# A change to a kernel

A Trainium2 kernel in raw Bass. Each change is traced through the code before it is run; then its result is given, and at the end why.

## The inputs

The reference program's inputs, by name, type and shape:

~~~text
x: float32 [2, 512, 512]
ctx_768: float32 [2, 8192, 384]
L0_xattn_Wq: float32 [512, 512]
L0_xattn_bq: float32 [512]
L0_xattn_Wk: float32 [384, 512]
L0_xattn_bk: float32 [512]
L0_xattn_Wv: float32 [384, 512]
L0_xattn_bv: float32 [512]
L0_xattn_W1: float32 [512, 1024]
L0_xattn_b1: float32 [1024]
L0_xattn_W2: float32 [1024, 512]
L0_xattn_b2: float32 [512]
L0_attn_ln1_g: float32 [512]
L0_attn_ln1_b: float32 [512]
L0_attn_ln2_g: float32 [512]
L0_attn_ln2_b: float32 [512]
L0_attn_rms_w: float32 [512]
L0_attn_in_proj_w: float32 [512, 1024]
L0_attn_conv_w: float32 [512, 4]
L0_attn_conv_b: float32 [512]
L0_attn_x_proj_w: float32 [512, 96]
L0_attn_dt_proj_w: float32 [64, 512]
L0_attn_dt_proj_b: float32 [512]
L0_attn_A_log: float32 [512, 16]
L0_attn_D_param: float32 [512]
L0_attn_out_proj_w: float32 [512, 512]
L0_attn_ffn_w1: float32 [512, 2048]
L0_attn_ffn_b1: float32 [2048]
L0_attn_ffn_w2: float32 [2048, 512]
L0_attn_ffn_b2: float32 [512]
L0_ffn_W_fc: float32 [2048, 512]
L0_ffn_b_fc: float32 [2048]
L0_ffn_A_fc: float32 [16, 512]
L0_ffn_B_fc: float32 [2048, 16]
L0_ffn_W_proj: float32 [512, 2048]
L0_ffn_b_proj: float32 [512]
L0_ffn_A_proj: float32 [16, 2048]
L0_ffn_B_proj: float32 [512, 16]
~~~

## The kernel

This version passes the check below. Parts that the changes do not touch are left out, as marked.

~~~python
from contextlib import ExitStack
import numpy as np
import concourse.bass as bass
from concourse import mybir
P = 128
F32 = mybir.dt.float32
F32R = mybir.dt.float32r
ALU = mybir.AluOpType
ACT = mybir.ActivationFunctionType
AX = mybir.AxisListType
NB = 2
NTOK = 512
NT = NTOK // P
D = 512
KD = D // P
# ... lines 16 to 21 left out
NG = NH // HG
# ... lines 23 to 29 left out
F1 = 2 * D
F2 = 4 * D
NS = 16
RK = 64
TAPS = 4
# ... lines 35 to 113 left out
    _seen[side_bank(_x)] = _x
FREED = {x: sum(y[0] == x[0] for y in list(SIDE_POS)[:n + 1]) for x, n in SIDE_POS.items()}
S_STEP = 2
S_SLOTS = 4
S_PER = NS // S_STEP
# ... lines 119 to 129 stand in the diff
MIX_0 = S_ALL + 2
LN2_0 = MIX_0 + 1
TURN_2 = LN2_0 + NT
# ... lines 133 to 154 stand in the diff
     + stage(1, "ffn2") + stage(0, "fc") + stage(0, "lora2") + stage(0, "proj")[:3] + stage(1, "ln3_T")
     + stage(0, "proj")[3:] + stage(1, "lora1") + stage(1, "fc") + stage(1, "lora2") + stage(1, "proj"))]
UNIT_BANK, UNIT_NTH, READY_AT = {}, {}, {}
_used, _signalled = [0] * 8, [0] * 8
for _banks, _units in SEGMENTS:
    for _n, _x in enumerate(_units):
        _k = _banks[_n % len(_banks)]
        UNIT_BANK[_x], UNIT_NTH[_x] = _k, _used[_k]
        _used[_k] += 1
        if _x[1] != "ssm":
            _signalled[_k] += 1
            READY_AT[_x] = _signalled[_k]
K = 1024
def emit(nc, t_in, out):
    with ExitStack() as ctx:
        def sem(name):
            return ctx.enter_context(nc.semaphore(name))
        def sb(name, shape, dt=F32, c=ctx):
            return c.enter_context(nc.sbuf_tensor(name, shape, dt))
        q_rows = nc.dram_tensor("q_rows", (2, P, KD, NTOK), F32, kind="Internal").ap()
        o_rows = nc.dram_tensor("o_rows", (NB, P, NH * NT, HE), F32, kind="Internal").ap()
        bc_rows = nc.dram_tensor("bc_rows", (NB, 2, NS * NTOK), F32, kind="Internal").ap()
# ... lines 177 to 192 left out
        s_var = [sem(f"s_var{b}") for b in range(NB)]
        s_std = [sem(f"s_std{b}") for b in range(NB)]
        s_ready = [sem(f"s_ready{i}") for i in range(8)]
        s_free = [sem(f"s_free{i}") for i in range(8)]
        s_norm = [sem(f"s_norm{b}") for b in range(NB)]
# ... lines 198 to 202 left out
        s_oload = [sem(f"s_oload{b}") for b in range(NB)]
# ... lines 204 to 222 left out
        s_xr = [sem(f"s_xr{b}") for b in range(NB)]
        s_sb = sem("s_sb")
        s_exp = sem("s_exp")
        s_pv = sem("s_pv")
        s_sum = sem("s_sum")
        s_den = sem("s_den")
        s_w = {n: sem(f"s_w_{n}") for n in ("bv", "w1", "w2", "m1b", "in", "outp", "m2s", "m3b", "row", "lora")}
# ... lines 230 to 235 stand in the diff
        s_bcst = sem("s_bcst")
        s_bc = [sem(f"s_bc{i}") for i in range(2)]
        s_abs = sem("s_abs")
        s_ln = sem("s_ln")
        s_delta = sem("s_delta")
# ... lines 241 to 248 left out
        ps = ctx.enter_context(nc.psum_tensor("ps", [P, 8, 512], F32))
        ident = sb("ident", [P, P])
        ones = sb("ones", [P, HD])
        cols = sb("cols", [P, 96])
        stats = [sb(f"stats{b}", [P, NT, 6]) for b in range(NB)]
        mv = [sb(f"mv{b}", [P, NT, 2]) for b in range(NB)]
        std = [sb(f"std{b}", [P, NT]) for b in range(NB)]
        msq = [sb(f"msq{b}", [P, NT]) for b in range(NB)]
        negA = sb("negA", [P, KD, NS])
# ... lines 258 to 261 left out
        for n, k in (("bq", KD), ("bk", KD), ("b1", F1 // P), ("conv_w", KD * TAPS), ("conv_b", KD),
# ... lines 263 to 265 left out
        def col(n, i=0):
            return cols[:, COL[n][0] + i:COL[n][0] + i + 1]
        def bank(w):
            return ps[:, UNIT_BANK[w], :]
# ... lines 270 to 272 left out
        qs = sb("qs", [P, NH, NTOK], F32R, att)
# ... lines 274 to 284 left out
        xqT = sb("xqT", [P, KD, NTOK], c=qscope)
        QH = sb("QH", [P, KD, NTOK], F32R, qscope)
        QL = sb("QL", [P, KD, NTOK], F32R, qscope)
        qscope.close()
        pf = sb("pf", [P, P_SLOTS, HG * NTOK], c=att)
        psum = sb("psum", [P, 2, HG * NTOK], c=att)
        ot = sb("ot", [P, NTOK], c=att)
        dt_ = sb("dt_", [P, NTOK], c=att)
# ... lines 293 to 301 left out
        def place(name, at, shape, dt=F32):
            with ExitStack() as c:
                if at:
                    sb("below_" + name, [P, at], mybir.dt.uint8, c)
                return sb(name, shape, dt, c)
        def pair(name, at, shape, dt=F32):
            return [place(f"{name}{b}", at + 8 * K * b, shape, dt) for b in range(NB)]
        x_res = pair("x_res", 0, [P, NT, D])
        tn = pair("tn", 16 * K, [P, NT, D])
        dx = pair("dx", 16 * K, [P, KD, NTOK])
        tTl = pair("tTl", 16 * K, [P, KD, NTOK], F32R)
        tT = pair("tT", 32 * K, [P, KD, NTOK])
        hr = pair("hr", 32 * K, [P, NT, D])
        delta = pair("delta", 32 * K, [P, KD, NTOK])
        tTh = pair("tTh", 32 * K, [P, KD, NTOK], F32R)
        xa = pair("xa", 48 * K, [P, NT, D])
        lBf_s = place("lBf_s", 48 * K, [LRS, F2], F32R)
# ... lines 319 to 325 stand in the diff
        BC = place("BC", 128 * K, [P, 2, 2, S_STEP, NTOK])
        w_in = place("w_in", 144 * K, [P, KD, 2 * D])
        w_x = place("w_x", 160 * K, [P, KD, RK + 2 * NS])
        rden = place("rden", 162 * K - 512, [P, NH * NT])
        w_dt = place("w_dt", 162 * K, [RK, D])
        dbc = place("dbc", 164 * K, [RK + 2 * NS, NTOK])
# ... lines 332 to 337 stand in the diff
        m3b = place("m3b", 200 * K, [P, 2, D])
        row = place("row", 204 * K, [P, D])
        wA = place("wA", 96 * K, [P, KD * F2])
        qA = place("qA", 96 * K, [P, KD * F2], F32R)
        wB = [place("wB0", 80 * K, [P, KD * F2 // 2]), place("wB1", 128 * K, [P, KD * F2 // 2])]
        qB = [place("qB0", 80 * K, [P, KD * F2 // 2], F32R), place("qB1", 128 * K, [P, KD * F2 // 2], F32R)]
        lBf = place("lBf", 128 * K, [LRS, F2])
        lBp = place("lBp", 136 * K, [LRS, D])
        lAf = place("lAf", 138 * K, [P, KD, LR])
        lAp = place("lAp", 139 * K, [P, F2 // P, LR])
        hidH = place("hidH", 144 * K, [P, F2 // P, NTOK], F32R)
        hidLs = [place("hidL_a", 64 * K, [P, F2 // P // 2, NTOK], F32R),
                 place("hidL_b", 176 * K, [P, F2 // P // 2, NTOK], F32R)]
        lAp_s = place("lAp_s", 192 * K, [P, F2 // P, 3, 2, LR], F32R)
        lBp_s = place("lBp_s", 198 * K, [LRS, D], F32R)
        ranks = place("ranks", 200 * K, [LRS, NTOK], F32R)
        lAf_s = place("lAf_s", 202 * K, [P, KD, 3, 2, LR], F32R)
# ... lines 355 to 361 left out
        def barrier(eng, n):
            eng.drain().then_inc(s_bar, 1)
            eng.wait_ge(s_bar, 5 * (n + 1))
        def unit_ready(eng, w):
            eng.wait_ge(s_ready[UNIT_BANK[w]], READY_AT[w])
        def unit_free(eng, w):
            eng.wait_ge(s_free[UNIT_BANK[w]], UNIT_NTH[w] + 1)
        def unit_emptied(eng, w):
            eng.wait_ge(s_free[UNIT_BANK[w]], UNIT_NTH[w] + 2)
        def piece_loaded(eng, n):
            eng.wait_ge(s_ring[n % RING], 16 * (n // RING + 1))
        def piece_used(eng, n):
            b, p = divmod(n, PER_BATCH)
            if p < PIECES_1:
                unit_ready(eng, (b, "ffn1", PIECE * p + PIECE - 1))
            elif p < PER_BATCH - 1:
                eng.wait_ge(s_piece, b * (PIECES_1 - 1) + p - PIECES_1 + 1)
            else:
                unit_ready(eng, (b, "ffn2", NT - 1))
# ... lines 381 to 386 left out
        def side_freed(eng, x):
            eng.wait_ge({"K": s_kfree, "V": s_vfree}[x[0]], FREED[x])
        def keys_stacked(eng, g):
            eng.wait_ge(s_ks[g % NG], (g // NG + 1) * (48 * HG))
        @block.sync
        def _(sp):
            sp.dma_start(cols[:, 0:COL["eps"][0]], t_in["cols"]).then_inc(s_small, 16)
            sp.dma_start(negA[:], t_in["A_log"].rearrange("(k p) n -> p k n", p=P)).then_inc(s_small, 16)
            def load_x(b):
                sp.dma_start(xin[:], t_in["x"][b:b + 1].rearrange("b (t p) d -> p (b t) d", p=P)
                             ).then_inc(s_x, 16)
            def load_context(c, i):
                half = slice(i * CH // 2, (i + 1) * CH // 2)
                b, at = divmod(c * CH + i * (CH // 2), SEQ)
                sp.dma_start(cT[:, :, half], t_in["ctxT"][b:b + 1, :, at:at + CH // 2]
                             .rearrange("b (k p) m -> p (b k) m", p=P)).then_inc(s_ctx[i], 16)
            load_x(0)
            for name, dst in (("Wk", Wk[:]), ("Wv", Wv[:])):
                sp.dma_start(dst, t_in[name].rearrange("(k p) n -> p k n", p=P)).then_inc(s_wkv, 16)
                if name == "Wk":
                    for i in range(2):
                        load_context(0, i)
                    sp.dma_start(Wq[:], t_in["Wq"].rearrange("(k p) n -> p k n", p=P)).then_inc(s_wq, 16)
            sp.wait_ge(s_norm[0], NT)
            load_x(1)
            for g in range(NG):
                unit_emptied(sp, (0, "q", g))
# ... lines 414 to 447 left out
            for g in range(NG):
                unit_emptied(sp, (1, "q", g))
# ... lines 450 to 452 left out
            for g in range(NGT):
                more = g % NG == 1 and g // NG + 1 < NB * NCH
# ... lines 455 to 472 left out
            def load_out(b):
                sp.dma_start(oin[b][:], o_rows[b]).then_inc(s_oload[b], 16)
            def load_residual(b):
                sp.dma_start(x_res[b][:], t_in["x"][b:b + 1].rearrange("b (t p) d -> p (b t) d", p=P)
# ... lines 477 to 483 stand in the diff
            sp.dma_start(m1b[:, 0:4, :], t_in["m1b"][:, 0:4, :]).then_inc(s_w["m1b"], 16)
            sp.dma_start(w_in[:], t_in["in_proj"].rearrange("(k p) n -> p k n", p=P)).then_inc(s_w["in"], 16)
            sp.dma_start(w_x[:], t_in["x_proj"].rearrange("(k p) n -> p k n", p=P)).then_inc(s_w["m2s"], 16)
            sp.dma_start(w_dt[:], t_in["dt_proj"]).then_inc(s_w["m2s"], 16)
            load_residual(1)
            sp.dma_start(m3b[:], t_in["m3b"][:, 0:2, :]).then_inc(s_w["m3b"], 16)
            sp.dma_start(row[:].unsqueeze(1), t_in["m3b"][:, 2:3, :]).then_inc(s_w["row"], 16)
            def store_bc(b):
                unit_emptied(sp, (b, "dbc", 0))
                sp.dma_start(bc_rows[b].rearrange("a (s n) -> (a s) n", s=NS), dbc[RK:RK + 2 * NS, :]
                             ).then_inc(s_bcst, 16)
                sp.wait_ge(s_bcst, b * 16 + 16)
            def load_bc(b, q):
                n, size = b * S_PER + q, S_STEP * NTOK
# ... lines 498 to 503 left out
            def load_piece(n):
# ... lines 505 to 507 left out
                if p < PIECES_1:
                    src = t_in["ffn_w1"][:, p * PIECE * P:(p + 1) * PIECE * P]
                else:
                    src = t_in["ffn_w2"][(p - PIECES_1) * PIECE * P:(p - PIECES_1 + 1) * PIECE * P, :]
# ... lines 512 to 516 left out
            unit_ready(sp, (1, "xw2", NT - 1))
            sp.dma_start(w_out[:], t_in["out_proj"].rearrange("(k p) n -> p k n", p=P)).then_inc(s_w["outp"], 16)
# ... lines 519 to 521 left out
            unit_ready(sp, (1, "dt", KD - 1))
# ... lines 523 to 540 left out
            for name, dst in (("A_fcT", lAf), ("A_projT", lAp)):
                sp.dma_start(dst[:], t_in[name].rearrange("(k p) n -> p k n", p=P)).then_inc(s_w["lora"], 16)
            for name, dst in (("B_fcT", lBf), ("B_projT", lBp)):
                sp.dma_start(dst[:], t_in[name]).then_inc(s_w["lora"], 16)
# ... lines 545 to 553 left out
            sp.dma_start(row[:].unsqueeze(1), t_in["m3b"][:, 3:4, :]).then_inc(s_w["row"], 16)
            for b in range(NB):
                for t in range(NT):
                    sp.wait_ge(s_fin_out, b * NT + t + 1)
                    sp.dma_start(out[b, t * P:(t + 1) * P, :], x_res[b][:, t, :]).then_inc(s_out, 16)
            sp.wait_ge(s_out, NB * NT * 16)
        @block.gpsimd
        def _(pool):
            pool.memset(ident[:], 0.0).then_inc(s_ident, 1)
# ... lines 563 to 582 left out
            for run in range(RUNS):
# ... lines 584 to 588 left out
                for n in range(ADDS):
# ... lines 590 to 592 left out
                    pool.tensor_tensor(acc, before, pf[:, tile % P_SLOTS, :], ALU.add).then_inc(s_sum, 1)
# ... lines 594 to 600 left out
        def _(dve):
            dve.memset(cols[:, COL["eps"][0]:COL["eps"][0] + 1], EPS).then_inc(s_eps, 1)
            for i in range(8):
                dve.memset(stats[0][:, 0, 0:1], 0.0).then_inc(s_free[i], 1)
                dve.wait_ge(s_free[i], 1)
# ... lines 606 to 608 left out
            def link(ins):
                links[0] += 1
                ins.then_inc(s_vch, 1)
                dve.wait_ge(s_vch, links[0])
            def empties(ins, w):
                ins.then_inc(s_free[UNIT_BANK[w]], 1)
                unit_emptied(dve, w)
            roots = [0] * NB
            def spread_of(b, t, src, rms=False):
# ... lines 618 to 621 left out
                if rms:
                    link(dve.tensor_tensor(var, mean, mean, ALU.mult))
                    dve.tensor_tensor(var, variance, var, ALU.add).then_inc(s_var[b], 1)
                else:
                    dve.tensor_scalar(var, variance, 0.0, None, ALU.add).then_inc(s_var[b], 1)
# ... lines 627 to 646 left out
            def turned(b, stage, dst):
                for t in range(NT):
                    unit_ready(dve, (b, stage, t))
                    w = (b, stage, t)
                    empties(dve.tensor_copy(dst[:, :, t * P:(t + 1) * P],
                                            bank(w).rearrange("p (k n) -> p k n", k=KD)), w)
# ... lines 653 to 664 left out
            def queries(b):
                for g in range(KD):
# ... lines 667 to 673 left out
                    dve.scalar_tensor_tensor(QL[:, g, :], bank(w), col("bq", g), QH[:, g, :].bitcast(F32),
                                             ALU.add, ALU.subtract).then_inc(s_free[UNIT_BANK[w]], 1)
# ... lines 676 to 684 left out
            def empty(x):
# ... lines 686 to 699 left out
                else:
# ... lines 701 to 709 left out
                    dve.tensor_tensor(o, o, parts, ALU.add).then_inc(s_wfree, 1)
# ... lines 711 to 727 left out
            for nth, (x, pieces) in enumerate(LEAD_IN):
                if nth == 2:
                    queries(0)
                    unit_emptied(dve, (0, "q", KD - 1))
                if nth == 6:
                    turned(1, "ln_q_T", xqT)
# ... lines 734 to 745 left out
            def attended(b):
                dve.wait_ge(s_oload[b], 16)
                link(dve.reciprocal(rden[:].unsqueeze(2), oin[b][:, :, HD:HE]))
                if b == 0:
                    dve.wait_ge(s_w["bv"], 16)
                for t in range(NT):
                    o = oin[b][:].rearrange("p (h t) e -> p h t e", t=NT)[:, :, t, 0:HD]
                    r = rden[:].rearrange("p (h t) -> p h t", t=NT)[:, :, t:t + 1]
                    link(dve.tensor_tensor(tn[b][:, t, :].rearrange("p (h d) -> p h d", h=NH), o,
                                           r.broadcast_to([P, NH, HD]), ALU.mult))
                    dve.tensor_tensor(tn[b][:, t, :], tn[b][:, t, :], m1b[:, 4, :], ALU.add).then_inc(s_norm[b], 1)
            var_of = {}
            def half_norm(b, h):
                k, second = divmod(h, 2)
                if not second:
                    if k < NT:
# ... lines 762 to 768 stand in the diff
                        var_of[b, k - 1, "hr"] = spread_of(b, k - 1, hr[b], rms=True)
                else:
                    if k < NT:
                        normalise(b, k, var_of[b, k, "x"], x_res[b], xa[b])
                        var_of[b, k, "xa"] = spread_of(b, k, xa[b])
# ... lines 774 to 780 stand in the diff
                empties(dve.tensor_copy(xip[:, f, TAPS:TAPS + NTOK], bank(w)), w)
                link(dve.tensor_scalar(xc[b][:, f, :], xip[:, f, 1:1 + NTOK], col("conv_w", f * TAPS),
                                       col("conv_b", f), ALU.mult, ALU.add))
                for j in range(1, TAPS):
                    last = dve.scalar_tensor_tensor(xc[b][:, f, :], xip[:, f, 1 + j:1 + j + NTOK],
                                                    col("conv_w", f * TAPS + j), xc[b][:, f, :],
                                                    ALU.mult, ALU.add)
                    if j < TAPS - 1:
                        link(last)
                last.then_inc(s_conv, 1)
# ... lines 791 to 801 stand in the diff
                if e == 0:
                    dve.wait_ge(s_xc, b * KD + KD)
                dve.tensor_tensor(dx[b][:, e, :], delta[b][:, e, :], xc[b][:, e, :], ALU.mult
                                  ).then_inc(s_delta, 1)
            def gate(b, e):
                w = (b, "ssm", e)
                dve.wait_ge(s_ysum, b * S_ALL + S_ALL - KD + (e + 1))
                if e == 0:
                    unit_emptied(dve, (b, "xz", 2 * KD - 1))
                empties(dve.scalar_tensor_tensor(xc[b][:, e, :], xc[b][:, e, :], col("Dp", e), bank(w),
                                                 ALU.mult, ALU.add), w)
                dve.tensor_tensor(zs[b][:, e, :], zs[b][:, e, :], xc[b][:, e, :], ALU.mult).then_inc(s_y, 1)
            def mixed(b, t):
                if t < NT:
                    w = (b, "mix_out", t)
                    unit_ready(dve, w)
                    empties(dve.tensor_tensor(xa[b][:, t, :], xa[b][:, t, :], bank(w), ALU.add), w)
                    var_of[b, t, "mix"] = spread_of(b, t, xa[b])
                if t > 0:
                    if t == 1 and b == 0:
                        dve.wait_ge(s_w["m3b"], 16)
                    normalise(b, t - 1, var_of[b, t - 1, "mix"], xa[b], tn[b], m3b[:, 0, :], m3b[:, 1, :],
                              signal=s_norm[b])
            def inputs(j):
# ... lines 826 to 833 left out
                    dve.wait_ge(s_ysum, j - S_SLOTS + 1)
                dve.tensor_tensor(bx[:, j % S_SLOTS, :, :], BC[:, n % 2, 0, :, :],
                                  dx[b][:, e, :].unsqueeze(1).broadcast_to([P, S_STEP, NTOK]),
                                  ALU.mult).then_inc(s_bx, 1)
# ... lines 838 to 868 stand in the diff
                conv(0, f)
            take_dbc(0)
            for e in range(KD):
                step_sizes(0, e)
            inputs(0)
            for j in range(PAIRS):
# ... lines 875 to 878 left out
                for s in range(S_STEP):
                    last = dve.tensor_tensor_scan(bx[:, slot, s, :], dA[:, slot, s, :], bx[:, slot, s, :], 0.0,
                                                  ALU.mult, ALU.add)
# ... lines 882 to 888 left out
            def stack_lora(src, dst):
                for r in (0, 2):
                    g = slice(r * LR2, (r + 1) * LR2)
                    link(dve.tensor_copy(dst[g, :], src[g, :]))
                g = slice(LR2, 2 * LR2)
                link(dve.tensor_copy(dst[g, :], src[g, :]))
                link(dve.tensor_tensor(dst[g, :], src[g, :], dst[g, :].bitcast(F32), ALU.subtract))
            def split_lora(src, dst):
                hi, lo = dst[:, :, 0, 0, :], dst[:, :, 0, 1, :]
                link(dve.tensor_copy(hi, src[:]))
                link(dve.tensor_tensor(lo, src[:], hi.bitcast(F32), ALU.subtract))
                for r in (1, 2):
                    link(dve.tensor_copy(dst[:, :, r, :, :], dst[:, :, 0, :, :].bitcast(F32)))
            def largest(i, srcs):
# ... lines 903 to 908 left out
                link(last)
# ... lines 910 to 933 left out
            def fed(b):
                for t in range(NT):
                    w = (b, "ffn2", t)
                    unit_ready(dve, w)
                    if t == 0 and b == 0:
                        dve.wait_ge(s_w["row"], 16)
# ... lines 940 to 967 left out
            def finished(b, t):
                w = (b, "proj", t)
                unit_ready(dve, w)
                ins = dve.scalar_tensor_tensor(x_res[b][:, t, :], bank(w), qstat[:, 1, 2:3], x_res[b][:, t, :],
                                               ALU.mult, ALU.add)
                ins.then_inc(s_free[UNIT_BANK[w]], 1)
                unit_emptied(dve, w)
                dve.tensor_tensor(x_res[b][:, t, :], x_res[b][:, t, :], row[:], ALU.add).then_inc(s_fin_out, 1)
# ... lines 976 to 984 left out
            dve.wait_ge(s_w["lora"], 64)
# ... lines 986 to 1000 left out
            dve.wait_ge(s_w["row"], 32)
# ... lines 1002 to 1012 left out
        def _(act):
# ... lines 1014 to 1028 left out
            def shrink(of):
# ... lines 1030 to 1032 left out
                act.activation(al[:], dm[:], ACT.Exp, scale=SCALE).then_inc(s_alpha, 1)
            def take_side(x):
                act.wait_ge(s_side, side_count(x))
                src = ps[:, side_bank(x), :]
                if x[0] == "K":
                    if x[1] > 0:
                        keys_stacked(act, x[1] - 1)
                    act.activation(KH[:, x[2] * 512:(x[2] + 1) * 512], src, ACT.Identity,
                                   bias=col("bk", x[1] % NG)).then_inc(s_kvh, 1)
                else:
                    v = V[:, x[1] % NG, x[2] * 16:(x[2] + 1) * 16, :]
                    act.copy(v.rearrange("p m d -> p (m d)"), src).then_inc(s_vfree, 1)
            def probabilities(u):
# ... lines 1046 to 1051 left out
                act.activation(pf[:, tile % P_SLOTS, j * NTOK:(j + 1) * NTOK], ps[:, S_BANK + u % S_BANKS, :],
                               ACT.Exp, scale=SCALE).then_inc(s_exp, 1)
            def take_out(of):
                act.wait_ge(s_pv, MT * (of + 1))
                act.copy(ot[:], ps[:, O_BANK, :]).then_inc(s_ot, 1)
            def take_sums(of):
                act.wait_ge(s_den, MT // NSUM * (of + 1))
                act.copy(dt_[:], ps[:, DEN_BANK, :]).then_inc(s_dt, 1)
# ... lines 1060 to 1066 left out
            for i in range(STEPS):
# ... lines 1068 to 1071 left out
                if i % UPG == 1 and 1 <= i // UPG <= NGT:
                    take_out(i // UPG - 1)
                if i % UPG == BURST * HG + 1 and 1 <= i // UPG <= NGT:
                    take_sums(i // UPG - 1)
                for x in work_at(i):
# ... lines 1077 to 1087 stand in the diff
                    root(b, k)
                if k > 0 and not second:
                    root(b, k - 1)
            def gated(b, f):
                w = (b, "xz", KD + f)
                unit_ready(act, w)
                act.activation(zs[b][:, f, :], bank(w), ACT.Silu).then_inc(s_free[UNIT_BANK[w]], 1)
            def convolved(b, f):
                act.wait_ge(s_conv, b * KD + (f + 1))
                act.activation(xc[b][:, f, :], xc[b][:, f, :], ACT.Silu).then_inc(s_xc, 1)
            def decays(b):
                for e in range(KD):
                    w = (b, "dt", e)
                    unit_ready(act, w)
                    act.activation(dx[b][:, e, :], bank(w), ACT.Abs, bias=col("dt_b", e)).then_inc(s_abs, 1)
                for e in range(KD):
                    act.wait_ge(s_abs, b * (2 * KD) + (e + 1))
                    act.activation(dx[b][:, e, :], dx[b][:, e, :], ACT.Exp, scale=-1.0).then_inc(s_abs, 1)
            def logs(b):
                for e in range(KD):
                    act.wait_ge(s_abs, b * (2 * KD) + KD + (e + 1))
                    act.activation(dx[b][:, e, :], dx[b][:, e, :], ACT.Ln, bias=1.0).then_inc(s_ln, 1)
            def fed(b, f):
                w = (b, "ffn1", f)
                unit_ready(act, w)
                act.activation(hid(f), bank(w), ACT.Relu, bias=col("ffn_b1", f)).then_inc(s_free[UNIT_BANK[w]], 1)
            def gelu(b, f):
                w = (b, "fc", f)
                unit_ready(act, w)
                act.activation(hid(f), bank(w), ACT.Gelu, bias=col("b_fc", f), scale=qstat[:, 0, 2:3]
                               ).then_inc(s_free[UNIT_BANK[w]], 1)
# ... lines 1119 to 1143 stand in the diff
            for j in range(PAIRS):
                b, i = divmod(j, S_ALL)
                q, e = divmod(i, KD)
                if q == 0:
                    act.wait_ge(s_delta, b * KD + (e + 1))
                if j >= S_SLOTS:
                    act.wait_ge(s_scan, j - S_SLOTS + 1)
                for s in range(S_STEP):
                    n = S_STEP * q + s
# ... lines 1153 to 1158 stand in the diff
                beside(j)
            for t in range(NT):
                root(1, t)
            for f in range(F2 // P):
                fed(1, f)
# ... lines 1164 to 1172 left out
        def _(pe):
            pe.wait_ge(s_ident, 2)
            pe.wait_ge(s_small, 32)
            def turn(b, stage, src, base):
                for t in range(NT):
                    w = (b, stage, t)
                    pe.wait_ge(s_norm[b], base + t + 1)
                    unit_free(pe, w)
                    for f in range(KD):
                        last = pe.transpose(bank(w)[:, f * P:(f + 1) * P], src[:, t, f * P:(f + 1) * P],
                                            ident[:])
                    last.then_inc(s_ready[UNIT_BANK[w]], 1)
            def turned(b, stage):
                unit_emptied(pe, (b, stage, NT - 1))
            def product(w, pairs):
                unit_free(pe, w)
                for i, (lhsT, rhs) in enumerate(pairs):
                    m = lhsT.free_size()
                    last = pe.matmul(bank(w)[0:m, 0:rhs.free_size()], lhsT, rhs, start=(i == 0),
                                     stop=(i == len(pairs) - 1))
                last.then_inc(s_ready[UNIT_BANK[w]], 1)
            def fill_side(x, pieces):
                dst = ps[:, side_bank(x), :]
# ... lines 1196 to 1218 left out
            def fill(x):
                pe.wait_ge(s_wfree, work_count(x))
                dst = work_bank(x)
# ... lines 1222 to 1264 left out
            def sums(run):
# ... lines 1266 to 1269 left out
                for j in range(HG):
                    last = pe.matmul(ps[j * HD:(j + 1) * HD, DEN_BANK, :], ones[:],
                                     psum[:, run % 2, j * NTOK:(j + 1) * NTOK], start=(r == 0),
# ... lines 1273 to 1281 left out
            def queries(b):
                turn(b, "ln_q_T", xq, 0)
                turned(b, "ln_q_T")
                pe.wait_ge(s_wq, 16)
                for g in range(KD):
                    product((b, "q", g), [(Wq[:, f, g * P:(g + 1) * P], xqT[:, f, :]) for f in range(KD)])
# ... lines 1288 to 1298 left out
            for g in range(KD):
                unit_emptied(pe, (1, "q", g))
# ... lines 1301 to 1303 left out
            for i in range(STEPS):
# ... lines 1305 to 1309 left out
                for x in work_at(i):
                    if x[0] != "A":
                        fill(x)
                if i > 0 and i % (BURST * HG) == 0 and i // (BURST * HG) - 1 <= BURSTS:
                    burst(i // (BURST * HG) - 1)
# ... lines 1315 to 1326 stand in the diff
                        pe.wait_ge(s_w["w2"], 16)
                    unit_emptied(pe, (b, "xw1", F1 // P - 1))
                product((b, "xw2", t), [(xhid[:, f, t * P:(t + 1) * P], xw2[:, f, :]) for f in range(F1 // P)])
            def xz(b, m):
                if m == 0:
                    turned(b, "rms_T")
# ... lines 1333 to 1338 stand in the diff
                pe.wait_ge(s_xc, b * KD + KD)
                product((b, "dbc", 0), [(w_x[:, f, :], xc[b][:, f, :]) for f in range(KD)])
            def dt_of(b):
                unit_emptied(pe, (b, "dbc", 0))
                for e in range(KD):
                    product((b, "dt", e), [(w_dt[:, e * P:(e + 1) * P], dbc[0:RK, :])])
            def mix(b, t):
                if t == 0:
                    pe.wait_ge(s_y, b * KD + KD)
                    if b == 0:
                        pe.wait_ge(s_w["outp"], 16)
                product((b, "mix_out", t), [(zs[b][:, f, t * P:(t + 1) * P], w_out[:, f, :]) for f in range(KD)])
            def up(b, m):
                if m == 0:
                    turned(b, "ln2_T")
# ... lines 1354 to 1357 left out
                product((b, "ffn1", m), [(w[:, f, m % PIECE * P:(m % PIECE + 1) * P], tT[b][:, f, :])
                                         for f in range(KD)])
            def down(b, k):
# ... lines 1361 to 1363 left out
                unit_emptied(pe, (b, "ffn1", k))
                w = ring[n % RING][:].rearrange("p (k n) -> p k n", k=PIECE)
                for t in range(NT):
                    x = (b, "ffn2", t)
                    if k == 0:
                        unit_free(pe, x)
                    last = pe.matmul(bank(x), hid(k)[:, t * P:(t + 1) * P], w[:, k % PIECE, :], start=(k == 0),
                                     stop=(k == F2 // P - 1))
                    if k == F2 // P - 1:
                        last.then_inc(s_ready[UNIT_BANK[x]], 1)
                if k % PIECE == PIECE - 1 and k < F2 // P - 1:
                    last.then_inc(s_piece, 1)
            def y_sum(j):
                b, i = divmod(j, S_ALL)
                q, e = divmod(i, KD)
                w = (b, "ssm", e)
# ... lines 1380 to 1382 left out
                for s in range(S_STEP):
                    last = pe.matmul(bank(w), ident[:], bx[:, j % S_SLOTS, s, :], start=(q == 0 and s == 0),
                                     stop=(q == S_PER - 1 and s == S_STEP - 1))
                last.then_inc(s_ysum, 1)
            def lora_down(b, stage, a, pairs):
                w = (b, stage, 0)
                unit_free(pe, w)
                for f in range(len(pairs)):
                    if stage == "lora2":
                        pe.wait_ge(s_hsplit, b * (F2 // P) + f + 1)
                    for i, x in enumerate(pairs[f]):
                        last = pe.matmul(bank(w)[0:LRS, :], a[:, f, :, :, :].rearrange("p r a l -> p (r a l)"), x,
                                         start=(f == 0 and i == 0), stop=(f == len(pairs) - 1 and i == 1))
                last.then_inc(s_ready[UNIT_BANK[w]], 1)
            def with_lora(x, pairs, lora, before):
                unit_free(pe, x)
                for i, (lhsT, rhs) in enumerate(pairs):
                    pe.matmul(bank(x), lhsT, rhs, start=(i == 0), stop=False)
                unit_emptied(pe, before)
                pe.matmul(bank(x), lora[0], lora[1], start=False, stop=True).then_inc(s_ready[UNIT_BANK[x]], 1)
            qAv = qA[:].rearrange("p (k n) -> p k n", k=KD)
            def wide(b):
                pe.wait_ge(s_quant, 1)
                for m in range(F2 // P):
                    with_lora((b, "fc", m), [(qAv[:, f, m * P:(m + 1) * P], x[b][:, f, :])
                                             for f in range(KD) for x in (tTh, tTl)],
                              (lBf_s[:, m * P:(m + 1) * P], ranks[:]), (b, "lora1", 0))
# ... lines 1410 to 1413 left out
                with_lora((b, "proj", t), [(x[:, t * P:(t + 1) * P], proj_weights(f))
                                           for f in range(F2 // P) for x in (hidH[:, f, :], hidL(f))],
                          (ranks[:, t * P:(t + 1) * P], lBp_s[:]), (b, "lora2", 0))
            def first_lora(b):
# ... lines 1418 to 1429 stand in the diff
                    dt_of(1)
                if MIX_0 <= j < MIX_0 + NT:
                    mix(0, j - MIX_0)
                if j == TURN_2:
                    turn(0, "ln2_T", tn[0], 3 * NT)
                if FFN1_0 <= j < FFN1_0 + F2 // P:
                    up(0, j - FFN1_0)
# ... lines 1437 to 1454 stand in the diff
            for k in range(PAIRS - FFN2_0, MIX_AT):
                down(0, k)
            for t in range(NT):
                mix(1, t)
            for k in range(MIX_AT, F2 // P):
                down(0, k)
            turn(1, "ln2_T", tn[1], 3 * NT)
            for m in range(8):
                up(1, m)
            turn(0, "ln3_T", xa[0], 4 * NT)
# ... lines 1465 to 1473 left out
            turn(1, "ln3_T", xa[1], 4 * NT)
# ... lines 1475 to 1479 left out
def kernel(**inputs):
# ... lines 1481 to 1490 left out
    conv_w = arr("L0_attn_conv_w").reshape(KD, P, TAPS).transpose(1, 0, 2).reshape(P, KD * TAPS)
    data = {
# ... lines 1493 to 1495 left out
        "W1": arr("L0_xattn_W1"), "W2": arr("L0_xattn_W2"),
        "cols": _np.concatenate([columns(arr("L0_xattn_bq")), columns(arr("L0_xattn_bk")),
                                 columns(arr("L0_xattn_b1")), conv_w, columns(arr("L0_attn_conv_b")),
# ... lines 1499 to 1512 left out
    arrays, t_in = {}, {}
    for name, a in data.items():
        a = _np.ascontiguousarray(a)
        arrays[f"in_{name}"] = a
        t_in[name] = nc.dram_tensor(f"in_{name}", a.shape, _mybir.dt.from_np(a.dtype), kind="ExternalInput").ap()
# ... lines 1518 to 1521 left out
~~~

## The check

Each version is built for the chip and then run in the instruction-level simulator with its race detector on. The run must end, and the outputs must be finite and agree with the reference within bounds. A version can fail by a data race, a semaphore race, a deadlock, NaN or inf, wrong values, a read of memory that it has not written, or a refusal by the build. The simulator fills memory that was never written with NaN and refuses most reads of bytes that still belong to an earlier tile.

## Change 1, to the kernel above

~~~diff
--- before.py
+++ after.py
@@ -119,11 +119,14 @@
 S_ALL = KD * S_PER
 PAIRS = NB * S_ALL
 EXP_LEAD = 3
-NORM_1 = 2
+XW2_1 = 0
+NORM_1 = 3
+DIAG_1 = 8
 TURN_1 = NORM_1 + 2 * (NT + 1) - 1
 XZ_1 = TURN_1 + 2
-CONV_1 = XZ_1 + 1
-DBC_1 = XZ_1 + 2 * KD
+CONV_1 = XZ_1 + KD
+Z_1 = (CONV_1 + KD, CONV_1 + KD + 2, CONV_1 + KD + 2, CONV_1 + KD + 3)
+DBC_1 = CONV_1 + KD + 1
 DT_1 = DBC_1 + 2
 DELTA_1 = DT_1 + 4
 GATE_0 = S_ALL - 2
@@ -133,22 +136,25 @@
 FFN1_0 = TURN_2 + 2
 FFN2_0 = FFN1_0 + F2 // P
 MIX_AT = PAIRS - FFN2_0 + 2
+AHEAD_1 = 5
 RING = 4
 PIECE = 4
 PIECES_1 = F2 // P // PIECE
 PER_BATCH = 2 * PIECES_1
 def stage(b, name):
     n = {"ln_q_T": NT, "q": KD, "att_T": NT, "xw1": F1 // P, "xw2": NT, "rms_T": NT, "xz": 2 * KD, "dbc": 1,
-         "dt": KD, "ssm": KD, "mix_out": NT, "ln2_T": NT, "ffn1": F2 // P, "ffn2": NT, "ln3_T": NT, "lora1": 1,
+         "dt": KD, "conv": KD, "ssm": KD, "mix_out": NT, "ln2_T": NT, "ffn1": F2 // P, "ffn2": NT, "ln3_T": NT, "lora1": 1,
          "fc": F2 // P, "lora2": 1, "proj": NT}[name]
     return [(b, name, i) for i in range(n)]
 ALL_BANKS = tuple(range(8))
 LOW, HIGH = ALL_BANKS[:4], ALL_BANKS[4:]
 SEGMENTS = [
     ((2, 3, 4, 5), stage(0, "ln_q_T") + stage(0, "q") + stage(1, "ln_q_T") + stage(1, "q")),
-    (ALL_BANKS, stage(0, "att_T") + stage(0, "xw1") + stage(1, "att_T") + stage(0, "xw2") + stage(1, "xw1")
-     + stage(0, "rms_T") + stage(0, "xz") + stage(0, "dbc") + stage(0, "dt")),
-    (LOW, stage(1, "xw2") + stage(1, "rms_T") + stage(1, "xz") + stage(1, "dbc") + stage(1, "dt")
+    (ALL_BANKS, stage(0, "att_T") + stage(0, "xw1") + stage(1, "att_T") + stage(0, "xw2")
+     + stage(1, "xw1")[:AHEAD_1] + stage(0, "rms_T") + stage(0, "xz")[:6] + stage(0, "dbc") + stage(0, "xz")[6:7]
+     + stage(0, "dt") + stage(0, "xz")[7:] + stage(1, "xw1")[AHEAD_1:]),
+    (LOW, stage(1, "xw2") + stage(1, "rms_T") + stage(1, "xz")[:KD] + stage(1, "conv") + stage(1, "xz")[KD:KD + 1]
+     + stage(1, "dbc") + stage(1, "xz")[KD + 1:] + stage(1, "dt")
      + stage(0, "mix_out") + stage(0, "ln2_T") + stage(0, "ffn1") + stage(0, "ffn2")),
     (HIGH, stage(0, "ssm") + stage(1, "ssm") + stage(1, "mix_out") + stage(1, "ln2_T")),
     (HIGH + LOW, stage(1, "ffn1")[:8] + stage(0, "ln3_T") + stage(1, "ffn1")[8:] + stage(0, "lora1")
@@ -230,6 +236,8 @@
         s_ring = [sem(f"s_ring{i}") for i in range(RING)]
         s_piece = sem("s_piece")
         s_lsplit = sem("s_lsplit")
+        s_diag = sem("s_diag")
+        s_hr = sem("s_hr")
         s_row = sem("s_row")
         s_xc = sem("s_xc")
         s_conv = sem("s_conv")
@@ -319,7 +327,7 @@
         xc = [place("xc0", 64 * K, [P, KD, NTOK]), place("xc1", 80 * K, [P, KD, NTOK])]
         zs = [place("zs0", 72 * K, [P, KD, NTOK]), place("zs1", 88 * K, [P, KD, NTOK])]
         xhid = place("xhid", 80 * K, [P, F1 // P, NTOK])
-        xw1 = place("xw1", 96 * K, [P, KD, F1])
+        xw1 = place("xw1", 96 * K, [P, 2, KD, F1 // 2])
         dA = place("dA", 96 * K, [P, S_SLOTS, S_STEP, NTOK])
         oin = [place(f"oin{b}", 112 * K + b * (8 * K + 256), [P, NH * NT, HE]) for b in range(NB)]
         bx = place("bx", 112 * K, [P, S_SLOTS, S_STEP, NTOK])
@@ -332,6 +340,7 @@
         m1b = place("m1b", 166 * K, [P, 5, D])
         xip = place("xip", 176 * K - 256, [P, KD, NTOK + TAPS])
         xw2 = place("xw2", 184 * K, [P, F1 // P, D])
+        diag = place("diag", 184 * K, [P, KD * TAPS, P])
         ring = [place(f"ring{i}", (144 + 8 * i) * K, [P, 4 * 512]) for i in range(RING)]
         hids = [place("hid_a", 64 * K, [P, F2 // P // 2, NTOK]), place("hid_b", 176 * K, [P, F2 // P // 2, NTOK])]
         w_out = place("w_out", 192 * K, [P, KD, D])
@@ -477,7 +486,9 @@
                              ).then_inc(s_xr[b], 16)
             load_out(0)
             sp.dma_start(m1b[:, 4:5, :], t_in["m1b"][:, 4:5, :]).then_inc(s_w["bv"], 16)
-            sp.dma_start(xw1[:], t_in["W1"].rearrange("(k p) n -> p k n", p=P)).then_inc(s_w["w1"], 16)
+            for i in range(2):
+                sp.dma_start(xw1[:, i, :, :], t_in["W1"][:, i * F1 // 2:(i + 1) * F1 // 2]
+                             .rearrange("(k p) n -> p k n", p=P)).then_inc(s_w["w1"], 16)
             load_out(1)
             sp.dma_start(xw2[:], t_in["W2"].rearrange("(k p) n -> p k n", p=P)).then_inc(s_w["w2"], 16)
             load_residual(0)
@@ -762,7 +773,6 @@
                         w = (b, "xw2", k)
                         unit_ready(dve, w)
                         empties(dve.tensor_tensor(x_res[b][:, k, :], x_res[b][:, k, :], bank(w), ALU.add), w)
-                        link(dve.tensor_tensor(x_res[b][:, k, :], x_res[b][:, k, :], m1b[:, 0, :], ALU.add))
                         var_of[b, k, "x"] = spread_of(b, k, x_res[b])
                     if k > 0:
                         normalise(b, k - 1, var_of[b, k - 1, "xa"], xa[b], hr[b], m1b[:, 1, :], m1b[:, 2, :])
@@ -774,7 +784,16 @@
                     if k > 0:
                         normalise(b, k - 1, var_of[b, k - 1, "hr"], hr[b], tn[b], m1b[:, 3, :], rms=True,
                                   signal=s_norm[b])
-                        link(dve.tensor_tensor(xa[b][:, k - 1, :], xa[b][:, k - 1, :], hr[b][:, k - 1, :], ALU.add))
+            def with_bias(b):
+                dve.wait_ge(s_xr[b], 16)
+                for t in range(NT):
+                    last = dve.tensor_tensor(x_res[b][:, t, :], x_res[b][:, t, :], m1b[:, 0, :], ALU.add)
+                link(last)
+            def add_norm(b):
+                for t in range(NT):
+                    last = dve.tensor_tensor(xa[b][:, t, :], xa[b][:, t, :], hr[b][:, t, :], ALU.add)
+                last.then_inc(s_hr, 1)
+                dve.wait_ge(s_hr, b + 1)
             def conv(b, f):
                 w = (b, "xz", f)
                 unit_ready(dve, w)
@@ -791,11 +810,11 @@
             def take_dbc(b):
                 w = (b, "dbc", 0)
                 unit_ready(dve, w)
-                if b > 0:
-                    dve.wait_ge(s_bcst, b * 16)
                 empties(dve.tensor_copy(dbc[:], bank(w)[0:RK + 2 * NS, :]), w)
             def step_sizes(b, e):
                 w = (b, "dt", e)
+                if e == 0:
+                    unit_ready(dve, (b, "xz", 2 * KD - 1))
                 dve.wait_ge(s_ln, b * KD + (e + 1))
                 empties(dve.tensor_scalar(delta[b][:, e, :], bank(w), col("dt_b", e), 0.0, ALU.add, ALU.max), w)
                 link(dve.tensor_tensor(delta[b][:, e, :], delta[b][:, e, :], dx[b][:, e, :], ALU.add))
@@ -838,31 +857,26 @@
             def beside(j):
                 if NORM_1 <= j < NORM_1 + 2 * (NT + 1):
                     half_norm(1, j - NORM_1)
-                if j == TURN_1 + 1:
-                    turned(1, "rms_T", tT[1])
-                if CONV_1 <= j < CONV_1 + KD:
-                    conv(1, j - CONV_1)
-                if j == DBC_1 + 1:
-                    take_dbc(1)
+                if j == TURN_1:
+                    add_norm(1)
                 if DELTA_1 <= j < DELTA_1 + KD:
                     step_sizes(1, j - DELTA_1)
                 if GATE_0 <= j < GATE_0 + KD:
                     gate(0, j - GATE_0)
                 if LN2_0 <= j <= LN2_0 + NT:
                     mixed(0, j - LN2_0)
-                if j == TURN_2 + 1:
-                    turned(0, "ln2_T", tT[0])
                 if GATE_0 + S_ALL <= j:
                     gate(1, j - GATE_0 - S_ALL)
             attended(0)
             turned(0, "att_T", tT[0])
             attended(1)
             turned(1, "att_T", tT[1])
-            dve.wait_ge(s_xr[0], 16)
-            dve.wait_ge(s_xr[1], 16)
             dve.wait_ge(s_w["m1b"], 16)
+            with_bias(0)
+            with_bias(1)
             for h in range(2 * (NT + 1)):
                 half_norm(0, h)
+            add_norm(0)
             turned(0, "rms_T", tT[0])
             link(dve.memset(xip[:, :, 0:TAPS], 0.0))
             for f in range(KD):
@@ -1077,11 +1091,36 @@
                     if x[0] == "M":
                         shrink(x[1])
             barrier(act, 0)
-            def hidden(b):
-                for f in range(F1 // P):
+            def hidden(b, fs):
+                for f in fs:
                     w = (b, "xw1", f)
                     unit_ready(act, w)
                     act.activation(xhid[:, f, :], bank(w), ACT.Relu, bias=col("b1", f)).then_inc(s_free[UNIT_BANK[w]], 1)
+            def turned(b, stage, dst):
+                for t in range(NT):
+                    w = (b, stage, t)
+                    unit_ready(act, w)
+                    act.copy(dst[:, :, t * P:(t + 1) * P], bank(w).rearrange("p (k n) -> p k n", k=KD)
+                             ).then_inc(s_free[UNIT_BANK[w]], 1)
+            def diagonals(f):
+                if f == 0:
+                    unit_ready(act, (1, "xw2", NT - 1))
+                for j in range(f * TAPS, (f + 1) * TAPS):
+                    last = act.activation(diag[:, j, :], ident[:], ACT.Identity, scale=col("conv_w", j))
+                last.then_inc(s_diag, 1)
+            def inner(f):
+                w = (1, "xz", f)
+                unit_ready(act, w)
+                act.copy(xip[:, f, TAPS:TAPS + NTOK], bank(w)).then_inc(s_free[UNIT_BANK[w]], 1)
+            def take_conv(f):
+                w = (1, "conv", f)
+                unit_ready(act, w)
+                act.activation(xc[1][:, f, :], bank(w), ACT.Silu, bias=col("conv_b", f)).then_inc(s_xc, 1)
+            def take_dbc(b):
+                w = (b, "dbc", 0)
+                unit_ready(act, w)
+                act.wait_ge(s_bcst, b * 16)
+                act.copy(dbc[:], bank(w)[0:RK + 2 * NS, :]).then_inc(s_free[UNIT_BANK[w]], 1)
             def half_roots(b, h):
                 k, second = divmod(h, 2)
                 if k < NT:
@@ -1119,25 +1158,37 @@
             def beside(j):
                 if NORM_1 <= j < NORM_1 + 2 * (NT + 1):
                     half_roots(1, j - NORM_1)
+                if DIAG_1 <= j < DIAG_1 + KD:
+                    diagonals(j - DIAG_1)
+                if j == TURN_1 + 1:
+                    act.wait_ge(s_hr, NB)
+                    turned(1, "rms_T", tT[1])
+                if XZ_1 + 1 <= j < XZ_1 + 1 + KD:
+                    inner(j - XZ_1 - 1)
                 if CONV_1 + 1 <= j < CONV_1 + 1 + KD:
-                    convolved(1, j - CONV_1 - 1)
-                if XZ_1 + KD + 1 <= j < XZ_1 + KD + 1 + KD:
-                    gated(1, j - XZ_1 - KD - 1)
+                    take_conv(j - CONV_1 - 1)
+                for f in range(KD):
+                    if j == Z_1[f] + 1:
+                        gated(1, f)
+                if j == DBC_1 + 1:
+                    take_dbc(1)
                 if j == DT_1 + 1:
                     decays(1)
                 if j == DT_1 + 2:
                     logs(1)
+                if j == TURN_2 + 1:
+                    turned(0, "ln2_T", tT[0])
                 if LN2_0 <= j < LN2_0 + NT:
                     root(0, j - LN2_0)
                 if FFN1_0 + 1 <= j < FFN1_0 + 1 + F2 // P:
                     fed(0, j - FFN1_0 - 1)
-            hidden(0)
+            hidden(0, range(F1 // P))
             for h in range(2 * (NT + 1)):
                 half_roots(0, h)
-            hidden(1)
+            hidden(1, range(AHEAD_1))
             for f in range(KD):
                 convolved(0, f)
-            for f in range(KD):
+            for f in range(KD - 1):
                 gated(0, f)
             decays(0)
             logs(0)
@@ -1153,6 +1204,9 @@
                     last = act.activation(dA[:, j % S_SLOTS, s, :], delta[b][:, e, :], ACT.Exp,
                                           scale=negA[:, e, n:n + 1])
                 last.then_inc(s_dA, 1)
+                if j == 1:
+                    hidden(1, range(AHEAD_1, F1 // P))
+                    gated(0, KD - 1)
                 if j >= EXP_LEAD:
                     beside(j - EXP_LEAD)
             for j in range(PAIRS - EXP_LEAD, PAIRS):
@@ -1315,12 +1369,14 @@
                 if side_at(i):
                     fill_side(*side_at(i))
             barrier(pe, 0)
-            def first_product(b):
-                turned(b, "att_T")
-                if b == 0:
-                    pe.wait_ge(s_w["w1"], 16)
-                for m in range(F1 // P):
-                    product((b, "xw1", m), [(xw1[:, f, m * P:(m + 1) * P], tT[b][:, f, :]) for f in range(KD)])
+            def first_product(b, ms):
+                if 0 in ms:
+                    turned(b, "att_T")
+                    if b == 0:
+                        pe.wait_ge(s_w["w1"], 32)
+                for m in ms:
+                    w = xw1[:, m // 4, :, m % 4 * P:(m % 4 + 1) * P]
+                    product((b, "xw1", m), [(w[:, f, :], tT[b][:, f, :]) for f in range(KD)])
             def second_product(b, t):
                 if t == 0:
                     if b == 0:
@@ -1333,6 +1389,12 @@
                     if b == 0:
                         pe.wait_ge(s_w["in"], 16)
                 product((b, "xz", m), [(w_in[:, f, m * P:(m + 1) * P], tT[b][:, f, :]) for f in range(KD)])
+            def conv(f):
+                if f == 0:
+                    pe.wait_ge(s_diag, KD)
+                unit_emptied(pe, (1, "xz", f))
+                product((1, "conv", f), [(diag[:, f * TAPS + j, :], xip[:, f, 1 + j:1 + j + NTOK])
+                                         for j in range(TAPS)])
             def dbc_of(b):
                 if b == 0:
                     pe.wait_ge(s_w["m2s"], 32)
@@ -1418,12 +1480,17 @@
                 turned(b, "ln3_T")
                 lora_down(b, "lora1", lAf_s, [(tTh[b][:, f, :], tTl[b][:, f, :]) for f in range(KD)])
             def beside(j):
-                if j < 2:
-                    second_product(1, 2 + j)
+                if XW2_1 <= j < XW2_1 + 2 * NT and (j - XW2_1) % 2 == 0:
+                    second_product(1, (j - XW2_1) // 2)
                 if j == TURN_1:
                     turn(1, "rms_T", tn[1], 2 * NT)
-                if XZ_1 <= j < XZ_1 + 2 * KD:
+                if XZ_1 <= j < XZ_1 + KD:
                     xz(1, j - XZ_1)
+                if CONV_1 <= j < CONV_1 + KD:
+                    conv(j - CONV_1)
+                for f in range(KD):
+                    if j == Z_1[f]:
+                        xz(1, KD + f)
                 if j == DBC_1:
                     dbc_of(1)
                 if j == DT_1:
@@ -1437,18 +1504,19 @@
                 if FFN2_0 <= j:
                     down(0, j - FFN2_0)
             turn(0, "att_T", tn[0], NT)
-            first_product(0)
+            first_product(0, range(F1 // P))
             turn(1, "att_T", tn[1], NT)
             for t in range(NT):
                 second_product(0, t)
-            first_product(1)
+            first_product(1, range(AHEAD_1))
             turn(0, "rms_T", tn[0], 2 * NT)
-            for m in range(2 * KD):
+            for m in range(6):
                 xz(0, m)
             dbc_of(0)
+            xz(0, 6)
             dt_of(0)
-            for t in range(2):
-                second_product(1, t)
+            xz(0, 7)
+            first_product(1, range(AHEAD_1, F1 // P))
             for j in range(PAIRS):
                 y_sum(j)
                 beside(j)
~~~

### Trace

1. The diff by hunk.
- Constants: NORM_1=3, TURN_1=12, XZ_1=14, CONV_1=18, Z_1=(22,24,24,25), DBC_1=23, DT_1=25, DELTA_1=29; GATE_0=30, TURN_2=39 and FFN1_0=41 stay.
- SEGMENTS: xw1 of batch 1 split at 5, xz(0,6) and xz(0,7) moved, new "conv" units in LOW.
- Semaphores s_diag, s_hr.
- xw1 becomes [P,2,KD,512], loaded by two DMAs; diag sits at 184K.
- DVE: bias and xa+hr moved into with_bias and add_norm; batch 1's turn, conv and dbc copy leave DVE.
- ACT: gains turned, diagonals, inner, take_conv, take_dbc, and a late hidden(1, 5..7) with gated(0,3).
- PE: split first_product, conv by diagonal matmuls, new schedule.

2. Bank order against PE order. The ALL_BANKS list has 45 units: att0 0-3, xw1_0 4-11, att1 12-15, xw2_0 16-19, xw1_1[0..4] 20-24, rms 25-28, xz0..5 29-34, dbc 35, xz6 36, dt 37-40, xz7 41, xw1_1[5..7] 42-44. PE issues exactly this order. LOW: xw2 on banks 0-3, rms_T 0-3, xz0..3 0-3, conv 0-3, xz4→0, dbc→1, xz5→2, xz6→3, xz7→0, dt→1,2,3,0. PE's `beside` gives j=22 xz4, 23 dbc, 24 xz5 and xz6, 25 xz7 and then dt, since the Z_1 loop stands before the DT_1 test. Every "conv" unit signals through `product`, so READY_AT counts agree.

3. Does the prologue deadlock? PE's xz7 takes bank 1, last held by xz4, freed by `gated(0, 0)` before `decays(0)`. xw1_1[5,6,7] take banks 2, 3, 4, freed by gated f=1, the dbc copy and gated f=2. gated(0,2) needs xz6, issued after dbc, which needs `s_xc` 4 from `convolved`, earlier on ACT. DVE's `step_sizes(0, 0)` now waits for xz7, which needs nothing from it. ssm(0,0) takes bank 4, freed by hidden(1,7), after exp(1) on ACT; exp(1) needs only delta(0,1). No cycle.

4. dA (96K, slots of 4K) overlays xw1 (96K-112K). Half 0 is 96K-104K, half 1 is 104K-112K. exp(0) and exp(1) write 96K-104K; half 0 is read by m=0..3, whose ready signals `hidden(1, range(AHEAD_1))` has awaited. m=5..7 read half 1; `if j == 1: hidden(1, range(AHEAD_1, F1 // P))` waits for them before exp(2) writes 104K. m=4 was awaited earlier. The overlay closes. Both W1 pieces add 16 and the wait is 32; m//4 and m%4 index columns 0..1023 correctly.

5. Is tT[0] overwritten while xz6 or xz7 still reads it? delta[0] shares 32K-40K with it. `unit_ready(dve, (b, "xz", 2 * KD - 1))` at e==0 holds the first delta write, and matmuls complete in program order, as the Trainium skill's TensorE page states, so xz6 is covered too. For batch 1, xz7 at j=25 is covered by the same line. tT[1] is read by xw1_1[5..7]; hr[1], over it, is written only after xw2(1,0) is ready, later on PE.

6. hr and the moved addition. `add_norm(1)` runs at DVE j=12, just after half_norm(1,9). ACT writes tT[1] over hr[1] only after `act.wait_ge(s_hr, NB)`, NB=2, met by both add_norms. The increment sits on the last of four adds; the earlier ones precede it on DVE, a strict FIFO queue with a drain between operations, as the skill describes. The adds touch disjoint rows. hr rows were already written by linked work. For batch 0, DVE itself waits before `turned(0, "rms_T", ...)`. mixed reads xa after that wait.

7. with_bias waits `s_xr[b]`, after `s_w["m1b"]`; the four adds are followed by `link(last)`. The xw2 add then comes with its own empties wait, so dropping the old link leaves spread_of ordered. The sum is the same up to rounding.

8. diag: 16*128*4 = 8192 bytes, 184K-192K, inside xw2 (184K-200K). `unit_ready(act, (1, "xw2", NT - 1))` precedes the first write. w_out starts at 192K and does not meet it. xip ends at 176K-256+8256 = 184K-192, below diag. hid_b (176K-192K) is written by fed(0,8) on ACT, long after take_conv saw every conv matmul ready.

9. conv values. diag[:, j] is ident scaled per partition by conv_w column j, so the product is w*xip; taps use `xip[:, f, 1 + j:1 + j + NTOK]` as on DVE, with conv_b added inside Silu. Four pairs, start on the first. Pad columns come from DVE's memset and stay intact, since inner writes from TAPS on. Does inner race DVE's conv(0,f)? `convolved(0, f)` waited on s_conv, set by its last read. PE waits `s_diag` 4 and `unit_emptied(pe, (1, "xz", f))`. xc[1] overlies xhid, whose last readers, xw2(1), were awaited by diagonals(0).

10. Loop deadlock. ACT iteration k+3 does beside(k) after an exp that needs scans through k-1. PE j=14 needs beside(13): scans through 12, available. PE j=21 needs inner(3), beside(18). PE j=23 needs take_conv(3), beside(22): scans through 21. PE j=25 needs gated(1,0) beside(23), take_dbc beside(24), gated(1,1..2) beside(25) and, for dt3 on bank 0, gated(1,3) beside(26): scans through 25, already done after y_sum(25). gated(1,3) stands before decays(1) there. DVE j=29 needs logs at ACT iteration 30: scans through 26. exp(32) needs delta(1,0), from DVE j=29. PE j=41 needs beside(40): scans through 39. Nothing circles.

11. SP's `unit_ready(sp, (1, "xw2", NT - 1))` now comes true at PE j=6 rather than 1. With both BC buffers filled ahead, q=0 and 1 cover j through 7. The lines between store_bc's definition and this wait are left out, so how many loads precede it is not printed; it is the one open point.

12. dbc(1) on ACT: `act.wait_ge(s_bcst, b * 16)` covers the store of batch 0, and decays(0) saw dt(0) ready, covering PE's reads. DVE's s_xc wait of 8 is met by take_conv's four increments. The s_free increments from ACT and DVE on one bank are chained through PE's free and ready signals. ACT reads of PSUM with per-partition scale are legal.

13. Weighing. Every new overlay has a printed wait. The riskiest access is exp's dA slots over xw1, closed by the j==1 hidden call; the residual doubt is SP's unprinted load order. The forecast is a pass.

Verdict before the run: it passes the check (chance of passing: 85 in 100).

### Result

The version deadlocked.

~~~text
DeadlockException: Deadlock detected!
simulate(): machine quiescent with 37 timeline(s) still parked — deadlock:
  core 0 I-1318: parked on SemWait { wait: SyncWait { sync_type: semaphore, id: 136, ant_name: Some("s_free1"), wait_mode: sem_ge_imm, wait_value: Some(12), wait_reg: None }, receive_overhead_ns: 0 }
  core 0 I-16735: parked on SemWait { wait: SyncWait { sync_type: semaphore, id: 127, ant_name: Some("s_ready0"), wait_mode: sem_ge_imm, wait_value: Some(11), wait_reg: None }, receive_overhead_ns: 8 }
  core 0 I-2899: parked on SemWait { wait: SyncWait { sync_type: semaphore, id: 113, ant_name: Some("s_absmax"), wait_mode: sem_ge_imm, wait_value: Some(1), wait_reg: None }, receive_overhead_ns: 35 }
  core 0 I-33076: parked on SemWait { wait: SyncWait { sync_type: semaphore, id: 135, ant_name: Some("s_free0"), wait_mode: sem_ge_imm, wait_value: Some(11), wait_reg: None }, receive_overhead_ns: 29 }
[cut]
~~~

## Trying a fix

PE is parked on `s_free0` >= 12 - 1 = 11, ACT on `s_ready0` >= 11; `s_free1` >= 12 is SP in `store_bc(1)`; the list is cut. Bank 0 takes six units from ALL_BANKS, then xw2, rms_T, xz0, conv0 and xz4 of batch 1, counted 6 to 10. So PE waits in `xz(1, 4)` for conv0 to be freed, and ACT waits in `gated(1, 0)` for xz4. The added `take_conv` reads the bank but raises only `s_xc`; the tenth release never comes. All four conv units need that release. Putting it on the reading activation matches every other unit; the two printed batch 1 waits on `s_xc` then must wait for those releases instead.

~~~diff
--- before.py
+++ after.py
@@ -820,5 +820,9 @@
                 link(dve.tensor_tensor(delta[b][:, e, :], delta[b][:, e, :], dx[b][:, e, :], ALU.add))
                 if e == 0:
-                    dve.wait_ge(s_xc, b * KD + KD)
+                    if b == 0:
+                        dve.wait_ge(s_xc, KD)
+                    else:
+                        for f in range(KD):
+                            unit_emptied(dve, (1, "conv", f))
                 dve.tensor_tensor(dx[b][:, e, :], delta[b][:, e, :], xc[b][:, e, :], ALU.mult
                                   ).then_inc(s_delta, 1)
@@ -1116,5 +1120,6 @@
                 w = (1, "conv", f)
                 unit_ready(act, w)
-                act.activation(xc[1][:, f, :], bank(w), ACT.Silu, bias=col("conv_b", f)).then_inc(s_xc, 1)
+                act.activation(xc[1][:, f, :], bank(w), ACT.Silu, bias=col("conv_b", f)
+                               ).then_inc(s_free[UNIT_BANK[w]], 1)
             def take_dbc(b):
                 w = (b, "dbc", 0)
@@ -1399,5 +1404,9 @@
                 if b == 0:
                     pe.wait_ge(s_w["m2s"], 32)
-                pe.wait_ge(s_xc, b * KD + KD)
+                if b == 0:
+                    pe.wait_ge(s_xc, KD)
+                else:
+                    for f in range(KD):
+                        unit_emptied(pe, (1, "conv", f))
                 product((b, "dbc", 0), [(w_x[:, f, :], xc[b][:, f, :]) for f in range(KD)])
             def dt_of(b):
~~~

Each conv activation now frees its bank, so `s_free0` reaches 11 and xz4 can start; the same holds for banks 1 to 3. The same increments tell PE and DVE that `xc[1]` is written, and later increments on a bank follow them through PE's own wait, so no semaphore race is expected. A wait on `s_xc` for 8 in a left-out line would hang, and code after the old stop has not yet run; both look less likely than a pass. Chance of passing: 82 in 100.

The patched version passed the check.

The pass confirms that the missing release was the fault and the check found no second one behind it; the patched version was not run on a chip. The patch is a cure and gives up nothing of the change. The waits for all four convolution units add no order over the old count of 8. "matches every other unit" goes too far: the release of lora1, for one, is not printed.

## Why change 1 failed

The rule comes from the code: `unit_free` waits until every earlier occupant of the bank has raised `s_free`, and `UNIT_NTH` counts each unit that SEGMENTS lists. Before the change, batch 1's convolution ran on DVE from SBUF and took no bank. A chip would hang too (not run): the Trainium skill's page on debugging hangs lists unsatisfiable semaphore waits as a cause.

The trace in hindsight. Step 10 went wrong, with step 2 preparing it. Step 2 placed "conv 0-3, xz4→0" and checked only the ready side: "Every "conv" unit signals through `product`, so READY_AT counts agree." The release side was assumed.

Step 10 then listed what PE needs at j=14, 21, 23, 25 and 41, skipped j=22 and concluded "Nothing circles." At j=22, `xz(1, KD)` waits for conv 0's release of bank 0. The entry for j=23 also left out conv 1's release of bank 1, which dbc needs, and j=24, where xz5 and xz6 need the banks of conv 2 and conv 3, was not listed. Step 3 had made exactly this check for the prologue by naming who frees each bank; in LOW, step 10 did not make it for xz4, dbc, xz5 and xz6, the units that follow conv on the four banks.

Step 9 checked conv's operands and step 12 counted `take_conv`'s increments on `s_xc`, and neither noted that the same line leaves `s_free` untouched. Beside it, `inner` and the ACT `take_dbc` both end in `.then_inc(s_free[UNIT_BANK[w]], 1)`, so the printed code showed the omission.

Step 12's remark that the `s_free` increments are chained on each bank missed that the chain stopped at conv; in the patched version it holds. Step 11's doubt about load order played no part in the failure.

To carry over. When a change adds units to a rotation of banks whose positions are counted, find for each new unit both the line that raises its ready semaphore and the line that raises its free semaphore, and compute the next occupant's wait value.
